# A change to a kernel

A Trainium2 kernel in raw Bass. Each change is traced through the code before it is run; then its result is given, and at the end why.

## The inputs

The reference program's inputs, by name, type and shape:

~~~text
x: float32 [128, 64, 128]
ctx_1024: float32 [128, 64, 128]
L0_attn_Wq: float32 [128, 128]
L0_attn_bq: float32 [128]
L0_attn_Wk: float32 [128, 128]
L0_attn_bk: float32 [128]
L0_attn_Wv: float32 [128, 128]
L0_attn_bv: float32 [128]
L0_ffn_gate_W: float32 [8, 128]
L0_ffn_w1_e: float32 [8, 128, 512]
L0_ffn_w3_e: float32 [8, 128, 512]
L0_ffn_w2_e: float32 [8, 512, 128]
L0_ffn_w1_s: float32 [8, 128, 64]
L0_ffn_w3_s: float32 [8, 128, 64]
L0_ffn_w2_s: float32 [8, 64, 128]
~~~

## The kernel

This version passes the check below. Parts that the changes do not touch are left out, as marked.

~~~python
from contextlib import ExitStack
import concourse.bass as bass
from concourse import mybir
F32 = mybir.dt.float32
F32R = mybir.dt.float32r
BF16 = mybir.dt.bfloat16
I32 = mybir.dt.int32
U32 = mybir.dt.uint32
ACT = mybir.ActivationFunctionType
ALU = mybir.AluOpType
AX = mybir.AxisListType
ds = bass.ds
P = 128
B, S, D = 128, 64, 128
T = B * S
GT = 4
GN = GT * P
NG = T // GN
NT = T // P
GB = GN // S
E, F, K = 8, 512, 2
FC = F // P
NS, FS = 8, 64
# ... lines 24 to 26 left out
Q_SCALE = float(D) ** -0.5
X_SCALE = 1.0 / S
ALPHA = 0.5
assert NS * FS == F and 2 * FC == E and NB % 2 == 0 and NG % 2 == 0 and NT <= 256 and 2 * P <= 256 and NB <= 256
class Done:
    def __init__(self, engine, sem, before=0):
        self.engine, self.sem, self.before, self.n = engine, sem, before, 0
    def add(self, instruction):
        self.n += 1
        return instruction.then_inc(self.sem, 1)
# ... lines 37 to 43 left out
        self.engine, self.sem, self.count = engine, sem, engine.alloc_register(name)
# ... lines 45 to 48 left out
        else:
            self.engine.wait_ge(self.sem, self.engine.snap(self.count))
            self.engine.reg_add(self.count, self.count, 1)
def over(ap, n):
# ... lines 53 to 66 stand in the diff
        x2_rows = nc.dram_tensor("x2_rows", (T, D), F32, kind="Internal").ap()
        x2T_cols = nc.dram_tensor("x2T_cols", (D, T), F32, kind="Internal").ap()
        y_rows = nc.dram_tensor("y_rows", (T * K + NB * P, D), F32, kind="Internal").ap()
        def group_rows(rows, g):
            return rows[ds(g * GN, GN), :].rearrange("(j p) d -> p j d", p=P)
        w_hi = sb("w_hi", [P, E + 1, 2, F], F32R)
        w_lo = sb("w_lo", [P, E + 1, 2, F], F32R)
        w2 = sb("w2", [P, E + 1, F])
        ident = sb("ident", [P, P])
        top_v = sb("top_v", [P, NT, 8])
        top_i = sb("top_i", [P, NT, K])
        gates = sb("gates", [P, K, NT])
        src_tab = sb("src_tab", [P, NB], U32)
        dst_tab = sb("dst_tab", [P, NB], U32)
        w_at = sb("w_at", [P, NB], I32)
        minus_half = sb("minus_half", [P, 2 * GT])
        iota_e = sb("iota_e", [P, E])
        before_m = sb("before_m", [P, P], BF16)
        ones_bf = sb("ones_bf", [P, P], BF16)
        ones_f = sb("ones_f", [P, NT])
        iota_row = sb("iota_row", [P, P], BF16)
        iota_blk = sb("iota_blk", [P, NB], BF16)
        first_slot = sb("first_slot", [P, NB])
        unused_row = sb("unused_row", [P, NB])
        tile_no = sb("tile_no", [P, NT])
        row_code = sb("row_code", [P, K])
        attention(nc, sem, bank, locals())
        x2_all = sb("x2_all", [P, NT, D])
        routing(nc, sem, bank, locals())
# ... lines 96 to 102 stand in the diff
    group_rows, x_rows, ctx_rows = m["group_rows"], m["x_rows"], m["ctx_rows"]
    x2_rows, x2T_cols = m["x2_rows"], m["x2T_cols"]
    w_hi, w_lo, w2, ident = m["w_hi"], m["w_lo"], m["w2"], m["ident"]
    top_v, top_i, minus_half = m["top_v"], m["top_i"], m["minus_half"]
    stack = ExitStack()
    with stack:
        def sb(name, shape, dt=F32):
            return stack.enter_context(nc.sbuf_tensor(name, shape, dt))
        def pair(name, shape, dt=F32):
# ... lines 112 to 131 stand in the diff
        ek = pair("ek", [P, GB, S])
        ev = sb("ev", [P, GB, S])
        qT = pair("qT", [P, GN])
        vn = sb("vn", [P, GB, S])
        v = pair("v", [P, GT, D])
        sc_a = sb("sc_a", [P, GT, P])
        sc_x = sb("sc_x", [P, GT, P])
        y1 = sb("y1", [P, GT, D])
        y2 = sb("y2", [P, GT, D])
        x1 = pair("x1_", [P, GT, D])
        x2 = pair("x2_", [P, GT, D])
        nmax = sb("nmax", [P, GT])
        kvmax = sb("kvmax", [P, 2, GB])
        kvbias = sb("kvbias", [P, 2, GB])
        sums = pair("sums", [P, GT + 2 * GB])
        rsum = pair("rsum", [P, GT + 2 * GB])
        st = pair("st", [P, GT, 6])
        mv = pair("mv", [P, GT, 2])
        ve = pair("ve", [P, GT])
# ... lines 151 to 165 stand in the diff
        def tiles(b):
            return bank[b][:, :].rearrange("p (j n) -> p j n", j=GT)
        def batches(b):
            return bank[b][:, :].rearrange("p (j n) -> p j n", j=GB)
        def later(g, n):
            return not isinstance(g, int) or g >= n
        def steps(engine, step, first, stages, split=None):
            def at_of(j, par, known):
                def at(s):
                    if known is not None and not 0 <= known - s < NG:
                        return None
                    return (j * 2 + par - s, j + (par - s) // 2, (par - s) % 2)
                return at
# ... lines 179 to 185 left out
            for i in range(NG, NG + stages - 1):
                if split and i - NG + first - 1 <= E:
                    split(i - NG + first - 1)
                step(at_of(i // 2, i % 2, i))
        FIRST, STAGES = 6, 6
        assert FIRST - 1 + STAGES - 1 >= E + 1
        PROJECT, SOFTEN, MIX, CROSS, TURN, TOP = range(STAGES)
# ... lines 193 to 207 stand in the diff
                    sp.dma_start(group_rows(x2_rows, g), x2[gp][:, :, :]).then_inc(stored[gp], 16)
                    sp.dma_start(x2T_cols[:, ds(g * GN, GN)], x2T[gp][:, :]).then_inc(stored[gp], 16)
                if now := at(2):
                    g, gj, gp = now
                    if later(g, 2):
                        sp.wait_ge(y_ok[0], g - 1)
                    sp.dma_start(x_res[gp][:, :, :], group_rows(x_rows, g)).then_inc(r_ld[gp], 16)
                if now := at(3):
                    g, gj, gp = now
# ... lines 217 to 222 stand in the diff
                    sp.wait_ge(lo_ok, n - 1)
                if n < E:
                    parts = (m["w1_e"][n], m["w3_e"][n])
                else:
                    parts = (m["w1_s"].rearrange("n d f -> d n f"), m["w3_s"].rearrange("n d f -> d n f"))
                for k, part in enumerate(parts):
                    at = to[:, k, :] if n < E else to[:, k, :].rearrange("d (n f) -> d n f", n=NS)
                    sp.dma_start(at, part).then_inc(w_ld[n % 2], 16)
                rows = m["w2_e"][n] if n < E else m["w2_s"].rearrange("n f d -> (n f) d")
                sp.dma_start(w2[:, n, :].rearrange("p (c d) -> p c d", c=FC),
                              rows.rearrange("(c p) d -> p c d", p=P)).then_inc(w2_ld, 16)
            def prepare(n):
                if n == 0:
                    load(0)
                if n < E:
                    load(n + 1)
            steps(sp, step, FIRST, 7, prepare)
            for par in range(2):
                sp.wait_ge(stored[par], 32 * (NG // 2))
        @block.gpsimd
# ... lines 243 to 255 stand in the diff
            def iota(to, pattern, base, each):
                c.add(nc.gpsimd.iota(to, pattern, base=base, channel_multiplier=each,
                                     allow_small_or_imprecise_dtypes=True))
            c.add(nc.gpsimd.memset(before_m[:, :], 1.0))
# ... lines 260 to 264 left out
            iota(iota_e[:, :], [[1, E]], 0, 0)
# ... lines 266 to 268 left out
            iota(unused_row[:, :], [[P, NB]], T * K + 1, 1)
            iota(tile_no[:, :], [[1, NT]], 0, 0)
            iota(row_code[:, :], [[1, K]], 1, K)
            def normalise(n, g, y, to):
                pool.wait_ge(ve_ok[n], g + 1)
                nc.gpsimd.tensor_tensor(rs[n][:, :], ve[n][:, :], minus_half[:, 0:GT], ALU.pow)
                nc.gpsimd.tensor_tensor(to[:, :, :], y[:, :, :], over(mv[n][:, :, 0], D),
                                        ALU.subtract).then_inc(rs_ok[n], 1)
                pool.wait_ge(rs_ok[n], g + 1)
# ... lines 278 to 293 stand in the diff
                        pool.wait_ge(stored[gp], 32 * gj)
                    normalise(1, g, y2, x2[gp])
            steps(pool, step, FIRST, STAGES)
        @block.tensor
# ... lines 298 to 308 stand in the diff
                return last
            def products(b, lhsT, rhs):
                for t in range(GT):
                    last = nc.tensor.matmul(bank[b][:, t * P:(t + 1) * P], lhsT(t), rhs(t), start=True, stop=True)
                return last
            def two(ap, t):
# ... lines 315 to 351 stand in the diff
                    pe.wait_ge(x2T_ok, g + 1)
                    for t in range(GT):
                        last = nc.tensor.matmul(bank[7][:, t * E:(t + 1) * E], x2T[gp][:, t * P:(t + 1) * P],
                                                gwT[:, :], start=True, stop=True)
# ... lines 356 to 387 stand in the diff
                    if later(g, 1):
                        pe.wait_ge(top_ok, g)
# ... lines 390 to 424 stand in the diff
                project, soften, mix, cross, turn, top = (at(s) for s in range(STAGES))
                if soften:
                    g, gj, gp = soften
                    act.wait_ge(qmax_ok, g + 1)
                    if later(g, 1):
                        act.wait_ge(qT_ps, g)
                    for t in range(GT):
# ... lines 432 to 447 stand in the diff
                    nc.scalar.activation(v[gp][:, :, :].rearrange("p t d -> p (t d)"), bank[0][:, :],
# ... lines 449 to 456 stand in the diff
                    for own in (slice(0, S), slice(S, P)):
                        last = nc.scalar.activation(sc_x[own, :, own], tiles(5)[own, :, own], ACT.Copy, scale=X_SCALE)
# ... lines 459 to 465 stand in the diff
                    act.wait_ge(x2T_ps, g + 1)
                    if later(g, 2):
                        act.wait_ge(stored[gp], 32 * gj)
                    nc.scalar.activation(x2T[gp][:, :], bank[7][:, :], ACT.Copy).then_inc(x2T_ok, 1)
            steps(act, step, FIRST, STAGES, split_hi)
            act.wait_ge(w2_ld, 16 * (E + 1))
        @block.vector
        def _(dve):
# ... lines 474 to 484 stand in the diff
                    last = nc.vector.bn_stats(st[n][:, t, :], y[:, t, :])
                last.then_inc(st_ok[n], 1)
                st_turn[n].wait(g + 1)
                for t in range(GT):
                    last = nc.vector.bn_aggr(mv[n][:, t, :], st[n][:, t, :])
                last.then_inc(mv_ok[n], 1)
                dve.wait_ge(mv_ok[n], g + 1)
# ... lines 492 to 507 stand in the diff
                    for t in range(GT):
                        last = nc.vector.max(vs[:, t, :], bank[7][:, t * E:(t + 1) * E])
                    last.then_inc(vs_ok, 1)
                    vs_turn.wait(g + 1)
                    for t in range(GT):
                        last = nc.vector.max_index(ix[:, t, :], vs[:, t, :], bank[7][:, t * E:(t + 1) * E])
                    last.then_inc(ix_ok, 1)
# ... lines 515 to 567 stand in the diff
    top_v, top_i, gates = m["top_v"], m["top_i"], m["gates"]
    src_tab, dst_tab, w_at = m["src_tab"], m["dst_tab"], m["w_at"]
    stack = ExitStack()
    with stack:
        def sb(name, shape, dt=F32):
            return stack.enter_context(nc.sbuf_tensor(name, shape, dt))
# ... lines 574 to 582 left out
        pick = [sb(f"pick{k}", [P, NT, E]) for k in range(K)]
        both = sb("both", [P, NT, E], BF16)
        cnt = sb("cnt", [P, E])
        cnt_i = [sb(f"cnt_i{n}", [P, E], I32) for n in range(2)]
        padded = sb("padded", [P, E])
        end = sb("end", [P, E])
        start = sb("start", [P, E])
        upto = sb("upto", [P, NT, E])
        pos = [sb(f"pos{n}", [P, NT, E]) for n in range(2)]
# ... lines 592 to 611 left out
        x_ld = sem("r_x_ld")
# ... lines 613 to 647 left out
        def _(sp):
            def step(g, j, par, first):
                if not (first and par == 0):
                    sp.wait_ge(x_lo_ok, g)
                sp.dma_start(x2T[:, :], x2T_cols[:, ds(g * GN, GN)]).then_inc(x_ld, 16)
                sp.dma_start(x2_all[:, ds(g * GT, GT), :], group_rows(x2_rows, g)).then_inc(all_ld, 16)
            groups(sp, step)
        @block.gpsimd
        def _(pool):
            def x_low(g, par):
                pool.wait_ge(x_hi_ok, g + 1)
                nc.gpsimd.tensor_tensor(x_lo[par][:, :], x2T[:, :], x_hi[par][:, :].bitcast(F32),
                                        ALU.subtract).then_inc(x_lo_ok, 1)
            def h_low(n, c):
                pool.wait_ge(h_hi_ok, n + 1)
                nc.gpsimd.tensor_tensor(h_lo[c][:, :], hT[c % 2][:, :], h_hi[c][:, :].bitcast(F32),
                                        ALU.subtract).then_inc(h_lo_ok, 1)
# ... lines 665 to 670 left out
            nc.gpsimd.tensor_tensor(e8[:, :, :], top_v[:, :, :], over(top_v[:, :, 0], 8),
                                    ALU.subtract).then_inc(exp_in, 1)
            x_low(0, 0)
            pool.wait_ge(w2_hi_ok, 1)
            nc.gpsimd.tensor_tensor(w2_lo[:, :], w2[:, SHARED, :], w2_hi[:, :].bitcast(F32),
                                    ALU.subtract).then_inc(w2_lo_ok, 1)
# ... lines 677 to 679 left out
        def _(pe):
# ... lines 681 to 692 left out
            def back(g, early=False):
# ... lines 694 to 696 left out
                for t in range(GT):
                    last = nc.tensor.transpose(bank[7][:, t * P:(t + 1) * P], sT[:, t * P:(t + 1) * P], ident[:, :])
                last.then_inc(s_ps, 1)
# ... lines 700 to 705 left out
            def step(g, j, par, first):
                pe.wait_ge(x_lo_ok, g + 1)
                for c in range(FC):
                    n = g * FC + c
                    for ps, done, k, b in ((g_ps, sg_ok, 0, 0), (u_ps, hT_ok, 1, 2)):
                        if not (first and par == 0 and c < 2):
                            pe.wait_ge(done, n - 1)
# ... lines 713 to 731 left out
        def _(act):
            act.wait_ge(exp_in, 1)
            nc.scalar.activation(e8[:, :, :], e8[:, :, :], ACT.Exp).then_inc(exp_ok, 1)
            def take(g, par):
                act.wait_ge(h_used, (g + 1) * FC)
                nc.scalar.activation(sT[:, :], bank[4 + par][:, :], ACT.Copy).then_inc(sT_ok, 1)
            def x_high(g, par):
                act.wait_ge(x_ld, 16 * (g + 1))
# ... lines 740 to 764 left out
        def _(dve):
# ... lines 766 to 810 left out
            def add(g):
                dve.wait_ge(all_ld, 16 * (g + 1))
                dve.wait_ge(s_ps, g + 1)
                at = x2_all[:, ds(g * GT, GT), :].rearrange("p t d -> p (t d)")
                nc.vector.scalar_tensor_tensor(at, bank[7][:, :], ALPHA / NS, at, ALU.mult,
                                               ALU.add).then_inc(added, 1)
# ... lines 817 to 866 left out
def experts(nc, sem, bank, m):
    w_hi, w_lo, w2, ident = m["w_hi"], m["w_lo"], m["w2"], m["ident"]
    src_tab, dst_tab, w_at = m["src_tab"], m["dst_tab"], m["w_at"]
    x2_rows, y_rows = m["x2_rows"], m["y_rows"]
    stack = ExitStack()
    with stack:
        def sb(name, shape, dt=F32):
            return stack.enter_context(nc.sbuf_tensor(name, shape, dt))
# ... lines 875 to 886 left out
        xT_ps = sem("e_xT_ps")
# ... lines 888 to 896 left out
        y_ok = sem("e_y_ok")
# ... lines 898 to 930 left out
        def _(pe):
# ... lines 932 to 948 left out
            def step(b, j, par, inner=False):
                other = 1 - par
                if inner or b < NB:
                    at = weights_at(at_reg, par)
# ... lines 953 to 960 left out
                if inner or 1 <= b <= NB:
                    pe.wait_ge(h_ok, b)
                    for c in range(FC):
                        last = nc.tensor.transpose(bank[4 + other][:, c * P:(c + 1) * P],
                                                   h[other][:, c * P:(c + 1) * P], ident[:, :])
                    last.then_inc(hT_ps, 1)
                if inner or b < NB:
                    product(bank[2 + par][:, :], x, at * 2 + F).then_inc(u_ps, 1)
                if inner or 2 <= b <= NB + 1:
                    before = weights_at(w2_at_reg, par)
                    pe.wait_ge(hT_ok, b - 1)
                    if inner or b >= 3:
                        pe.wait_ge(y_ok, b - 2)
                    for c in range(FC):
                        last = nc.tensor.matmul(bank[6][:, 0:D], hT[par][:, c * P:(c + 1) * P],
                                                w2[:, :, :].rearrange("p e f -> p (e f)")[:, ds(before + c * D, D)],
                                                start=(c == 0), stop=(c == FC - 1))
                    last.then_inc(y_ps, 1)
# ... lines 979 to 982 left out
        def _(act):
            def x_high(b, par):
                act.wait_ge(xT_ps, b + 1)
                nc.scalar.activation(x_hi[par][:, :], bank[7][:, 0:P], ACT.Copy).then_inc(x_hi_ok, 1)
            x_high(0, 0)
            def step(b, j, par, inner=False):
# ... lines 989 to 996 left out
                if inner or 1 <= b <= NB:
                    act.wait_ge(hT_ps, b)
                    nc.scalar.activation(hT[other][:, :], bank[4 + other][:, :], ACT.Copy).then_inc(hT_ok, 1)
            steps(act, step)
        @block.vector
        def _(dve):
            def stage(b, par):
                nc.vector.tensor_copy(src[par][:, :], src_tab[:, ds(b, 1)]).then_inc(src_ok, 1)
            def take_x(b, par):
                dve.wait_ge(x_hi_ok, b + 1)
                nc.vector.tensor_tensor(x_lo[par][:, :], bank[7][:, 0:P], x_hi[par][:, :].bitcast(F32),
                                        ALU.subtract).then_inc(x_lo_ok, 1)
# ... lines 1009 to 1012 left out
            def step(b, j, par, inner=False):
                other = 1 - par
                if inner or b >= 3:
# ... lines 1016 to 1019 left out
                    nc.vector.tensor_copy(y[other][:, :], bank[6][:, 0:D]).then_inc(y_ok, 1)
# ... lines 1021 to 1024 left out
                if inner or b < NB:
                    dve.wait_ge(sg_ok, b + 1)
                    dve.wait_ge(u_ps, b + 1)
                    nc.vector.tensor_tensor(h[par][:, :], sg[par][:, :], bank[2 + par][:, :],
                                            ALU.mult).then_inc(h_ok, 1)
            steps(dve, step)
def combine(nc, sem, bank, m):
    x2_all, gates, minus_half, y_rows, out_rows = m["x2_all"], m["gates"], m["minus_half"], m["y_rows"], m["out_rows"]
    group_rows = m["group_rows"]
    stack = ExitStack()
    with stack:
        def sb(name, shape, dt=F32):
            return stack.enter_context(nc.sbuf_tensor(name, shape, dt))
        def pair(name, shape):
            return [sb(f"{name}{n}", shape) for n in range(2)]
# ... lines 1040 to 1061 left out
        def later(g, n):
            return not isinstance(g, int) or g >= n
        @block.sync
        def _(sp):
            def load(g, r):
                sp.dma_start(yk[r][:, :, :, :].rearrange("p t k d -> p t (k d)"),
                             both[ds(g * GN, GN), :].rearrange("(t p) d -> p t d", p=P)).then_inc(y_ld[r], 16)
            def store(g, par):
                sp.wait_ge(res_ok, g + 1)
                sp.dma_start(group_rows(out_rows, g), res[par][:, :, :]).then_inc(stored[par], 16)
# ... lines 1072 to 1074 left out
            for g in range(R, 2 * R):
                sp.wait_ge(gated_ok, g - R + 1)
# ... lines 1077 to 1079 left out
            with sp.Fori(2, NG // R) as j:
                for r in range(R):
                    g = j * R + r
                    sp.wait_ge(gated_ok, g - R + 1)
# ... lines 1084 to 1087 left out
            for n in range(2):
                sp.wait_ge(stored[n], 16 * (NG // 2))
        @block.scalar
        def _(act):
            def step(g, j, r):
# ... lines 1093 to 1095 left out
                for k in range(K):
                    for t in range(GT):
                        last = nc.scalar.activation(gated[k][r % 2][:, t, :], yk[r][:, t, k, :], ACT.Copy,
                                                    scale=gates[:, k, ds(g * GT + t, 1)])
                last.then_inc(gated_ok, 1)
            groups(act, step)
        @block.vector
        def _(dve):
            st_turn = Turns(dve, st_ok, "n_f_st", R + 1)
            def step(g, j, r):
# ... lines 1106 to 1109 left out
                if later(g, 2):
                    dve.wait_ge(moved_ok, g - 1)
                dve.wait_ge(part_ok, g + 1)
                nc.vector.tensor_tensor(z[par][:, :, :], part[:, :, :], x2_all[:, ds(g * GT, GT), :],
                                        ALU.add).then_inc(z_ok, 1)
                dve.wait_ge(z_ok, g + 1)
                for t in range(GT):
                    last = nc.vector.bn_stats(st[:, t, :], z[par][:, t, :])
                last.then_inc(st_ok, 1)
                st_turn.wait(g + 1)
                for t in range(GT):
                    last = nc.vector.bn_aggr(mv[par][:, t, :], st[:, t, :])
                last.then_inc(mv_ok, 1)
# ... lines 1123 to 1126 left out
        def _(pool):
            def step(g, j, r):
# ... lines 1129 to 1131 left out
                if later(g, 2):
                    pool.wait_ge(stored[par], 16 * (j * (R // 2) + r // 2))
                nc.gpsimd.tensor_tensor(res[par][:, :, :], z[par][:, :, :], over(mv[par][:, :, 0], D),
                                        ALU.subtract).then_inc(moved_ok, 1)
                pool.wait_ge(moved_ok, g + 1)
# ... lines 1137 to 1143 stand in the diff
    import concourse.bacc as _bacc
    from concourse import mybir as _mybir
# ... lines 1146 to 1153 stand in the diff
    decoder(nc, *args, out)
    r = _run(nc, [arrays], core_ids=[0])
    return r.results[0]["out_0_dram"]
~~~

## The check

Each version is built for the chip and then run in the instruction-level simulator with its race detector on. The run must end, and the outputs must be finite and agree with the reference within bounds. A version can fail by a data race, a semaphore race, a deadlock, NaN or inf, wrong values, a read of memory that it has not written, or a refusal by the build. The simulator fills memory that was never written with NaN and refuses most reads of bytes that still belong to an earlier tile. The race detector takes semaphore waits and drains, with what follows from them, as order. Queue order serves between TensorE's matmuls and transposes, except in the row-tile case below; on another engine it does not order a compute instruction's write after an earlier compute instruction's read, whatever the distance. It also counts as data races, when nothing orders them, two engines on one PSUM bank and 32-partition quadrant, reads included; two matmuls from different row tiles of one tiling mode into one bank and quadrant; and two Pool instructions in which different Q7 cores both read or both write the same 16 partitions, the cores being counted from each operand's start partition. A wait on an engine's compute instruction covers its earlier compute instructions. Most reads of SBUF or PSUM bytes last written under another tensor's name are refused, padding included.

## Change 1, to the kernel above

~~~diff
--- before.py
+++ after.py
@@ -53,14 +53,17 @@
     return ap.unsqueeze(2).broadcast_to([ap.shape[0], ap.shape[1], n])
 def across(ap, n):
     return ap.unsqueeze(1).broadcast_to([ap.shape[0], n, ap.shape[1]])
-def decoder(nc, x, ctx, wq, bq, wk, bk, wv, bv, gate_w, w1_e, w3_e, w2_e, w1_s, w3_s, w2_s, out):
+def decoder(nc, x, xT, ctx, ctxT, wqT, bq, wkT, bk, wvT, bv, gwT_in, w1_e, w3_e, w2_e, w1_s, w3_s, w2_s, out):
     stack = ExitStack()
     with stack:
         def sb(name, shape, dt=F32):
             return stack.enter_context(nc.sbuf_tensor(name, shape, dt))
         def sem(name):
             return stack.enter_context(nc.semaphore(name))
-        bank = [stack.enter_context(nc.psum_tensor(f"bank{i}", [P, 512], F32)) for i in range(8)]
+        low = [stack.enter_context(nc.psum_tensor(f"bank{i}", [P, 512], F32)) for i in range(2)]
+        kv_bank = stack.enter_context(nc.psum_tensor("bank23", [P, 2, 512], F32))
+        high = [stack.enter_context(nc.psum_tensor(f"bank{i}", [P, 512], F32)) for i in range(4, 8)]
+        bank = [*low, kv_bank[:, 0, :], kv_bank[:, 1, :], *high]
         x_rows = x.rearrange("b s d -> (b s) d")
         ctx_rows = ctx.rearrange("b s d -> (b s) d")
         out_rows = out.rearrange("b s d -> (b s) d")
@@ -96,7 +99,8 @@
         experts(nc, sem, bank, locals())
         combine(nc, sem, bank, locals())
 def attention(nc, sem, bank, m):
-    bk, bv, bq, gate_w = m["bk"], m["bv"], m["bq"], m["gate_w"]
+    bk, bv, bq = m["bk"], m["bv"], m["bq"]
+    xT_cols, ctxT_cols, kv_bank = m["xT"], m["ctxT"], m["kv_bank"]
     iota_e, before_m, ones_bf, ones_f = m["iota_e"], m["before_m"], m["ones_bf"], m["ones_f"]
     iota_row, iota_blk, first_slot = m["iota_row"], m["iota_blk"], m["first_slot"]
     unused_row, tile_no, row_code = m["unused_row"], m["tile_no"], m["row_code"]
@@ -112,20 +116,20 @@
             return [sb(f"{name}{n}", shape, dt) for n in range(2)]
         def sems(names):
             return [sem(n) for n in names.split()]
-        w_raw = sb("w_raw", [P, 3, D])
-        gw_raw = sb("gw_raw", [E, D])
         wT = sb("wT", [P, 3, D])
         gwT = sb("gwT", [P, E])
-        bq_row = sb("bq_row", [1, GT, D])
-        ones_row = sb("ones_row", [1, P])
+        bq_two = sb("bq_two", [2, GT * D])
+        bq_hi = sb("bq_hi", [2, GT * D], F32R)
+        bq_lo = sb("bq_lo", [2, GT * D])
+        bq_hl = sb("bq_hl", [P, GT * D], F32R)
+        ones_two = sb("ones_two", [P, P], F32R)
         bkv = sb("bkv", [P, 2])
         mask_a = sb("mask_a", [P, P])
-        x_in = pair("x_in", [P, GT, D])
+        xT_in = pair("xT_in", [P, GN])
+        cT_in = pair("cT_in", [P, GN])
         x_res = pair("x_res", [P, GT, D])
         c_in = pair("c_in", [P, GT, D])
         w_in = pair("w_in", [P, 2, F])
-        xT = sb("xT", [P, GN])
-        cT = sb("cT", [P, GN])
         x1T = sb("x1T", [P, GN])
         x2T = pair("x2T", [P, GN])
         eq = sb("eq", [P, GT, D])
@@ -151,15 +155,14 @@
         rs = pair("rs", [P, GT])
         vs = sb("vs", [P, GT, 8])
         ix = sb("ix", [P, GT, 8], U32)
-        small_in, bias_in, consts, wT_ps, wT_ok, hi_ok, lo_ok, w2_ld = sems(
-            "small_in bias_in consts wT_ps wT_ok hi_ok lo_ok w2_ld")
+        small_in, bias_in, bkv_in, consts, bhi_ok, blo_ok, bhl_ok, hi_ok, lo_ok, w2_ld = sems(
+            "small_in bias_in bkv_in consts bhi_ok blo_ok bhl_ok hi_ok lo_ok w2_ld")
         x_ld, r_ld, c_ld, w_ld, stored = (sems(f"{n}0 {n}1") for n in ("x_ld", "r_ld", "c_ld", "w_ld", "stored"))
-        xT_ps, xT_ok, q_ps, k_ps, v_ps, qmax_ok, kmax_ok, vmax_ok, kbias_ok, vbias_ok = sems(
-            "xT_ps xT_ok q_ps k_ps v_ps qmax_ok kmax_ok vmax_ok kbias_ok vbias_ok")
-        eq_ok, ek_ok, ev_ok, rsum_ok, vn_ok, qT_ps, qT_ok, vT_ps, v_ok = sems(
-            "eq_ok ek_ok ev_ok rsum_ok vn_ok qT_ps qT_ok vT_ps v_ok")
-        sa_ps, sa_ok, o1_ps, cT_ps, cT_ok, x1T_ps, x1T_ok, sx_ps, sx_ok, o2_ps = sems(
-            "sa_ps sa_ok o1_ps cT_ps cT_ok x1T_ps x1T_ok sx_ps sx_ok o2_ps")
+        q_ps, k_ps, kv_ps, qmax_ok, kvmax_ok, kvbias_ok = sems("q_ps k_ps kv_ps qmax_ok kvmax_ok kvbias_ok")
+        eq_ok, ek_ok, ev_ok, rk_ok, rv_ok, rq_ok, vn_ok, kn_ok, qT_ps, qT_ok, vT_ps, v_ok = sems(
+            "eq_ok ek_ok ev_ok rk_ok rv_ok rq_ok vn_ok kn_ok qT_ps qT_ok vT_ps v_ok")
+        sa_ps, sa_ok, o1_ps, x1T_ps, x1T_ok, sx_ps, sx_ok, o2_ps = sems(
+            "sa_ps sa_ok o1_ps x1T_ps x1T_ok sx_ps sx_ok o2_ps")
         y_ok, st_ok, mv_ok, ve_ok, rs_ok, xn_ok = (
             sems(f"{n}1 {n}2") for n in ("y_ok", "st_ok", "mv_ok", "ve_ok", "rs_ok", "xn_ok"))
         x2T_ps, x2T_ok, l_ps, vs_ok, ix_ok, top_ok = sems("x2T_ps x2T_ok l_ps vs_ok ix_ok top_ok")
@@ -193,15 +196,15 @@
         block = stack.enter_context(nc.Block())
         @block.sync
         def _(sp):
-            for n, w in enumerate((m["wq"], m["wk"], m["wv"])):
-                sp.dma_start(w_raw[:, n, :], w).then_inc(small_in, 16)
-            sp.dma_start(gw_raw[:, :], gate_w).then_inc(small_in, 16)
+            for n, w in enumerate((m["wqT"], m["wkT"], m["wvT"])):
+                sp.dma_start(wT[:, n, :], w).then_inc(small_in, 16)
+            sp.dma_start(gwT[:, :], m["gwT_in"]).then_inc(small_in, 16)
             def step(at):
                 if now := at(0):
                     g, gj, gp = now
                     if later(g, 2):
-                        sp.wait_ge(xT_ps, g - 1)
-                    sp.dma_start(x_in[gp][:, :, :], group_rows(x_rows, g)).then_inc(x_ld[gp], 16)
+                        sp.wait_ge(kv_ps, g - 1)
+                    sp.dma_start(xT_in[gp][:, :], xT_cols[:, ds(g * GN, GN)]).then_inc(x_ld[gp], 16)
                 if now := at(6):
                     g, gj, gp = now
                     sp.wait_ge(x2T_ok, g + 1)
@@ -217,6 +220,7 @@
                     if later(g, 2):
                         sp.wait_ge(o2_ps, g - 1)
                     sp.dma_start(c_in[gp][:, :, :], group_rows(ctx_rows, g)).then_inc(c_ld[gp], 16)
+                    sp.dma_start(cT_in[gp][:, :], ctxT_cols[:, ds(g * GN, GN)]).then_inc(c_ld[gp], 16)
             def load(n):
                 to = w_in[n % 2]
                 if n >= 2:
@@ -243,13 +247,15 @@
         def _(pool):
             c = Done(pool, consts)
             c.add(nc.gpsimd.memset(ident[:, :], 0.0))
-            c.add(nc.gpsimd.memset(ones_row[:, :], 1.0))
+            c.add(nc.gpsimd.memset(bq_hl[:, :].bitcast(F32), 0.0))
+            c.add(nc.gpsimd.memset(ones_two[:, :].bitcast(F32), 0.0))
             c.add(nc.gpsimd.memset(minus_half[:, :], -0.5))
             c.add(nc.gpsimd.memset(sc_x[:, :, :], 0.0))
             c.add(nc.gpsimd.memset(mask_a[:, :], 0.0))
             c.wait()
             c.link(nc.gpsimd.memset(mask_a[0:S, 0:S], Q_SCALE))
             c.link(nc.gpsimd.memset(mask_a[S:P, S:P], Q_SCALE))
+            c.add(nc.gpsimd.memset(ones_two[0:2, :].bitcast(F32), 1.0))
             c.add(nc.gpsimd.affine_select(out=ident[:, :], in_=ident[:, :], compare_op=ALU.not_equal, fill=1.0,
                                           base=0, pattern=[[-1, P]], channel_multiplier=1))
             assert c.n == N_CONSTS
@@ -278,16 +284,21 @@
                 nc.gpsimd.tensor_tensor(to[:, :, :], to[:, :, :], over(rs[n][:, :], D),
                                         ALU.mult).then_inc(xn_ok[n], 1)
             def step(at):
+                if now := at(SOFTEN):
+                    g, gj, gp = now
+                    pool.wait_ge(rk_ok, g + 1)
+                    nc.gpsimd.tensor_tensor(ek[gp][:, :, :], ek[gp][:, :, :], over(rsum[gp][:, GT:GT + GB], S),
+                                            ALU.mult).then_inc(kn_ok, 1)
+                    pool.wait_ge(rv_ok, g + 1)
+                    if later(g, 1):
+                        pool.wait_ge(vT_ps, g)
+                    nc.gpsimd.tensor_tensor(vn[:, :, :], ev[:, :, :], over(rsum[gp][:, GT + GB:], S),
+                                            ALU.mult).then_inc(vn_ok, 1)
                 if now := at(MIX):
                     g, gj, gp = now
                     if later(g, 2):
                         pool.wait_ge(y_ok[1], g - 1)
                     normalise(0, g, y1, x1[gp])
-                if now := at(SOFTEN):
-                    g, gj, gp = now
-                    pool.wait_ge(rsum_ok, g + 1)
-                    nc.gpsimd.tensor_tensor(vn[:, :, :], ev[:, :, :], over(rsum[gp][:, GT + GB:], S),
-                                            ALU.mult).then_inc(vn_ok, 1)
                 if now := at(CROSS):
                     g, gj, gp = now
                     if later(g, 2):
@@ -298,11 +309,7 @@
         def _(pe):
             pe.wait_ge(small_in, 16 * 4)
             pe.wait_ge(consts, N_CONSTS)
-            for n in range(3):
-                nc.tensor.transpose(bank[0][:, n * D:(n + 1) * D], w_raw[:, n, :], ident[:, :])
-            nc.tensor.transpose(bank[0][:, 3 * D:3 * D + E], gw_raw[:, :], ident[0:E, 0:E]).then_inc(wT_ps, 1)
-            pe.wait_ge(wT_ok, 1)
-            pe.wait_ge(bias_in, 16 * 3)
+            pe.wait_ge(bhl_ok, 1)
             def transposes(b, of):
                 for t in range(GT):
                     last = nc.tensor.transpose(bank[b][:, t * P:(t + 1) * P], of(t), ident[:, :])
@@ -315,37 +322,14 @@
                 return ap[:, 2 * t:2 * t + 2, :].rearrange("p a s -> p (a s)")
             def step(at):
                 project, soften, mix, cross, turn, top = (at(s) for s in range(STAGES))
-                if project:
-                    g, gj, gp = project
-                    pe.wait_ge(x_ld[gp], 16 * (gj + 1))
-                    if mix:
-                        pe.wait_ge(qT_ok, g - 1)
-                    elif soften:
-                        pe.wait_ge(xT_ok, g)
-                    transposes(0, lambda t: x_in[gp][:, t, :]).then_inc(xT_ps, 1)
-                if cross:
-                    g, gj, gp = cross
-                    pe.wait_ge(c_ld[gp], 16 * (gj + 1))
-                    if later(g, 1):
-                        pe.wait_ge(sx_ok, g)
-                    transposes(5, lambda t: c_in[gp][:, t, :]).then_inc(cT_ps, 1)
                 if mix:
                     g, gj, gp = mix
                     pe.wait_ge(qT_ok, g + 1)
+                    pe.wait_ge(kn_ok, g + 1)
                     if later(g, 1):
                         pe.wait_ge(y_ok[0], g)
                     products(4, lambda t: two(ek[gp], t), lambda t: qT[gp][:, t * P:(t + 1) * P]).then_inc(sa_ps, 1)
-                if cross:
-                    g, gj, gp = cross
-                    pe.wait_ge(xn_ok[0], g + 1)
-                    if later(g, 1):
-                        pe.wait_ge(y_ok[1], g)
-                    transposes(6, lambda t: x1[gp][:, t, :]).then_inc(x1T_ps, 1)
-                if mix:
-                    g, gj, gp = mix
                     pe.wait_ge(vn_ok, g + 1)
-                    if project:
-                        pe.wait_ge(xT_ok, g + 3)
                     transposes(0, lambda t: two(vn, t)).then_inc(vT_ps, 1)
                 if top:
                     g, gj, gp = top
@@ -356,32 +340,29 @@
                     last.then_inc(l_ps, 1)
                 if cross:
                     g, gj, gp = cross
-                    pe.wait_ge(cT_ok, g + 1)
-                    pe.wait_ge(x1T_ok, g + 1)
-                    products(5, lambda t: cT[:, t * P:(t + 1) * P],
-                             lambda t: x1T[:, t * P:(t + 1) * P]).then_inc(sx_ps, 1)
-                if mix:
-                    g, gj, gp = mix
-                    pe.wait_ge(v_ok, g + 1)
-                    pe.wait_ge(sa_ok, g + 1)
-                    products(4, lambda t: sc_a[:, t, :], lambda t: v[gp][:, t, :]).then_inc(o1_ps, 1)
-                if project:
-                    g, gj, gp = project
-                    pe.wait_ge(xT_ok, g + 1)
-                    if soften:
-                        pe.wait_ge(eq_ok, g)
-                    nc.tensor.matmul(bank[1][:, :], ones_row[:, :], bq_row[:, :, :].rearrange("a j d -> a (j d)"),
-                                     start=True, stop=False)
-                    for t in range(GT):
-                        last = nc.tensor.matmul(bank[1][:, t * P:(t + 1) * P], xT[:, t * P:(t + 1) * P],
-                                                wT[:, 0, :], start=False, stop=(t == GT - 1))
-                    last.then_inc(q_ps, 1)
+                    pe.wait_ge(xn_ok[0], g + 1)
+                    if later(g, 1):
+                        pe.wait_ge(y_ok[1], g)
+                    transposes(6, lambda t: x1[gp][:, t, :]).then_inc(x1T_ps, 1)
                 if soften:
                     g, gj, gp = soften
                     pe.wait_ge(eq_ok, g + 1)
                     if mix:
                         pe.wait_ge(v_ok, g)
                     transposes(0, lambda t: eq[:, t, :]).then_inc(qT_ps, 1)
+                if mix:
+                    g, gj, gp = mix
+                    pe.wait_ge(v_ok, g + 1)
+                    pe.wait_ge(sa_ok, g + 1)
+                    products(4, lambda t: sc_a[:, t, :], lambda t: v[gp][:, t, :]).then_inc(o1_ps, 1)
+                if cross:
+                    g, gj, gp = cross
+                    pe.wait_ge(c_ld[gp], 32 * (gj + 1))
+                    pe.wait_ge(x1T_ok, g + 1)
+                    if later(g, 1):
+                        pe.wait_ge(sx_ok, g)
+                    products(5, lambda t: cT_in[gp][:, t * P:(t + 1) * P],
+                             lambda t: x1T[:, t * P:(t + 1) * P]).then_inc(sx_ps, 1)
                 if turn:
                     g, gj, gp = turn
                     pe.wait_ge(xn_ok[1], g + 1)
@@ -390,35 +371,44 @@
                     transposes(7, lambda t: x2[gp][:, t, :]).then_inc(x2T_ps, 1)
                 if project:
                     g, gj, gp = project
-                    if later(g, 1):
+                    pe.wait_ge(x_ld[gp], 16 * (gj + 1))
+                    if soften:
                         pe.wait_ge(ek_ok, g)
-                    nc.tensor.matmul(bank[2][:, :], wT[:, 1, :], xT[:, :], start=True, stop=True).then_inc(k_ps, 1)
+                    nc.tensor.matmul(bank[2], wT[:, 1, :], xT_in[gp][:, :], start=True, stop=True).then_inc(k_ps, 1)
                 if cross:
                     g, gj, gp = cross
                     pe.wait_ge(sx_ok, g + 1)
                     products(6, lambda t: sc_x[:, t, :], lambda t: c_in[gp][:, t, :]).then_inc(o2_ps, 1)
                 if project:
                     g, gj, gp = project
-                    if later(g, 1):
+                    if soften:
                         pe.wait_ge(ev_ok, g)
-                    nc.tensor.matmul(bank[3][:, :], wT[:, 2, :], xT[:, :], start=True, stop=True).then_inc(v_ps, 1)
+                    nc.tensor.matmul(bank[3], wT[:, 2, :], xT_in[gp][:, :], start=True, stop=True).then_inc(kv_ps, 1)
+                if project:
+                    g, gj, gp = project
+                    if soften:
+                        pe.wait_ge(eq_ok, g)
+                    nc.tensor.matmul(bank[1][:, :], ones_two[:, :], bq_hl[:, :], start=True, stop=False)
+                    for t in range(GT):
+                        last = nc.tensor.matmul(bank[1][:, t * P:(t + 1) * P], xT_in[gp][:, t * P:(t + 1) * P],
+                                                wT[:, 0, :], start=False, stop=(t == GT - 1))
+                    last.then_inc(q_ps, 1)
             steps(pe, step, FIRST, STAGES)
         @block.scalar
         def _(act):
-            act.dma_start(bq_row[:, :, :], bq.rearrange("(a b n) -> a b n", a=1, b=1).broadcast_to([1, GT, D])
-                          ).then_inc(bias_in, 16)
-            act.dma_start(bkv[:, 0:1], bk.rearrange("(n a) -> n a", a=1)).then_inc(bias_in, 16)
-            act.dma_start(bkv[:, 1:2], bv.rearrange("(n a) -> n a", a=1)).then_inc(bias_in, 16)
-            act.wait_ge(wT_ps, 1)
-            nc.scalar.activation(wT[:, :, :].rearrange("p a d -> p (a d)"), bank[0][:, 0:3 * D], ACT.Copy)
-            nc.scalar.activation(gwT[:, :], bank[0][:, 3 * D:3 * D + E], ACT.Copy).then_inc(wT_ok, 1)
+            act.dma_start(bq_two[:, :].rearrange("a (j d) -> a j d", j=GT),
+                          bq.rearrange("(a b n) -> a b n", a=1, b=1).broadcast_to([2, GT, D])).then_inc(bias_in, 16)
+            act.dma_start(bkv[:, 0:1], bk.rearrange("(n a) -> n a", a=1)).then_inc(bkv_in, 16)
+            act.dma_start(bkv[:, 1:2], bv.rearrange("(n a) -> n a", a=1)).then_inc(bkv_in, 16)
+            act.wait_ge(bias_in, 16)
+            nc.scalar.activation(bq_hi[:, :], bq_two[:, :], ACT.Copy).then_inc(bhi_ok, 1)
             def split_hi(n):
                 act.wait_ge(w_ld[n % 2], 32 * (n // 2 + 1))
                 nc.scalar.activation(w_hi[:, n, :, :], w_in[n % 2][:, :, :], ACT.Copy).then_inc(hi_ok, 1)
             def exps(n, e, gp):
                 for b in range(GB):
                     col = GT + n * GB + b
-                    last = nc.scalar.activation(e[:, b, :], batches(2 + n)[:, b, :], ACT.Exp,
+                    last = nc.scalar.activation(e[:, b, :], kv_bank[:, n, :].rearrange("p (j n) -> p j n", j=GB)[:, b, :], ACT.Exp,
                                                 bias=kvbias[:, n, b:b + 1], accum_out=sums[gp][:, col:col + 1])
                 return last
             def step(at):
@@ -432,16 +422,6 @@
                         last = nc.scalar.activation(eq[:, t, :], tiles(1)[:, t, :], ACT.Exp, bias=nmax[:, t:t + 1],
                                                     accum_out=sums[gp][:, t:t + 1])
                     last.then_inc(eq_ok, 1)
-                if project:
-                    g, gj, gp = project
-                    act.wait_ge(xT_ps, g + 1)
-                    nc.scalar.activation(xT[:, :], bank[0][:, :], ACT.Copy).then_inc(xT_ok, 1)
-                if cross:
-                    g, gj, gp = cross
-                    act.wait_ge(cT_ps, g + 1)
-                    nc.scalar.activation(cT[:, :], bank[5][:, :], ACT.Copy).then_inc(cT_ok, 1)
-                    act.wait_ge(x1T_ps, g + 1)
-                    nc.scalar.activation(x1T[:, :], bank[6][:, :], ACT.Copy).then_inc(x1T_ok, 1)
                 if mix:
                     g, gj, gp = mix
                     act.wait_ge(vT_ps, g + 1)
@@ -449,8 +429,16 @@
                                          ACT.Copy).then_inc(v_ok, 1)
                 if soften:
                     g, gj, gp = soften
-                    act.wait_ge(kbias_ok, g + 1)
+                    act.wait_ge(kvbias_ok, g + 1)
                     exps(0, ek[gp], gp).then_inc(ek_ok, 1)
+                if cross:
+                    g, gj, gp = cross
+                    act.wait_ge(x1T_ps, g + 1)
+                    nc.scalar.activation(x1T[:, :], bank[6][:, :], ACT.Copy).then_inc(x1T_ok, 1)
+                if soften:
+                    g, gj, gp = soften
+                    act.wait_ge(qT_ps, g + 1)
+                    nc.scalar.activation(qT[gp][:, :], bank[0][:, :], ACT.Copy).then_inc(qT_ok, 1)
                 if cross:
                     g, gj, gp = cross
                     act.wait_ge(sx_ps, g + 1)
@@ -459,7 +447,8 @@
                     last.then_inc(sx_ok, 1)
                 if soften:
                     g, gj, gp = soften
-                    act.wait_ge(vbias_ok, g + 1)
+                    if later(g, 1):
+                        act.wait_ge(vn_ok, g)
                     exps(1, ev, gp).then_inc(ev_ok, 1)
                 if turn:
                     g, gj, gp = turn
@@ -474,11 +463,6 @@
             st_turn = [Turns(dve, st_ok[n], f"n_st{n}", 5 - n) for n in range(2)]
             l_turn = Turns(dve, l_ps, "n_l", 2)
             vs_turn = Turns(dve, vs_ok, "n_vs", 2)
-            def bias(n, g, done, ok):
-                dve.wait_ge(done, g + 1)
-                nc.vector.scalar_tensor_tensor(kvbias[:, n, :], kvmax[:, n, :], bkv[:, n:n + 1],
-                                               bkv[:, n:n + 1].broadcast_to([P, GB]),
-                                               ALU.subtract, ALU.add).then_inc(ok, 1)
             def stats(n, g, y):
                 dve.wait_ge(y_ok[n], g + 1)
                 for t in range(GT):
@@ -492,16 +476,23 @@
                 nc.vector.tensor_scalar(ve[n][:, :], mv[n][:, :, 1], EPS, None, ALU.add).then_inc(ve_ok[n], 1)
             def step(at):
                 project, soften, mix, cross, turn, top = (at(s) for s in range(STAGES))
+                if soften:
+                    g, gj, gp = soften
+                    dve.wait_ge(kv_ps, g + 1)
+                    nc.vector.reduce_max(kvmax[:, :, :].rearrange("p a b -> p (a b)"),
+                                         kv_bank[:, :, :].rearrange("p a (b s) -> p (a b) s", s=S),
+                                         AX.X, negate=True).then_inc(kvmax_ok, 1)
+                    dve.wait_ge(kvmax_ok, g + 1)
+                    for n in range(2):
+                        last = nc.vector.scalar_tensor_tensor(kvbias[:, n, :], kvmax[:, n, :], bkv[:, n:n + 1],
+                                                              bkv[:, n:n + 1].broadcast_to([P, GB]),
+                                                              ALU.subtract, ALU.add)
+                    last.then_inc(kvbias_ok, 1)
                 if mix:
                     g, gj, gp = mix
                     dve.wait_ge(sa_ps, g + 1)
                     nc.vector.tensor_tensor(sc_a[:, :, :], tiles(4), across(mask_a[:, :], GT),
                                             ALU.mult).then_inc(sa_ok, 1)
-                if soften:
-                    g, gj, gp = soften
-                    dve.wait_ge(v_ps, g + 1)
-                    nc.vector.reduce_max(kvmax[:, 1, :], batches(3), AX.X, negate=True).then_inc(vmax_ok, 1)
-                    bias(1, g, vmax_ok, vbias_ok)
                 if top:
                     g, gj, gp = top
                     l_turn.wait(g + 1)
@@ -515,53 +506,56 @@
                     dve.wait_ge(ix_ok, g + 1)
                     nc.vector.tensor_copy(top_v[:, ds(g * GT, GT), :], vs[:, :, :])
                     nc.vector.tensor_copy(top_i[:, ds(g * GT, GT), :], ix[:, :, 0:K]).then_inc(top_ok, 1)
+                if soften:
+                    g, gj, gp = soften
+                    dve.wait_ge(eq_ok, g + 1)
+                    nc.vector.reciprocal(rsum[gp][:, 0:GT], sums[gp][:, 0:GT]).then_inc(rq_ok, 1)
+                    dve.wait_ge(ek_ok, g + 1)
+                    nc.vector.reciprocal(rsum[gp][:, GT:GT + GB], sums[gp][:, GT:GT + GB]).then_inc(rk_ok, 1)
                 if mix:
                     g, gj, gp = mix
                     dve.wait_ge(o1_ps, g + 1)
                     dve.wait_ge(r_ld[gp], 16 * (gj + 1))
+                    dve.wait_ge(rq_ok, g + 1)
                     if later(g, 1):
                         dve.wait_ge(xn_ok[0], g)
                     for t in range(GT):
                         last = nc.vector.scalar_tensor_tensor(y1[:, t, :], tiles(4)[:, t, :], rsum[gp][:, t:t + 1],
                                                               x_res[gp][:, t, :], ALU.mult, ALU.add)
                     last.then_inc(y_ok[0], 1)
-                if mix:
-                    g, gj, gp = mix
                     stats(0, g, y1)
-                if project:
-                    g, gj, gp = project
-                    dve.wait_ge(q_ps, g + 1)
-                    nc.vector.reduce_max(nmax[:, :], tiles(1), AX.X, negate=True).then_inc(qmax_ok, 1)
                 if soften:
                     g, gj, gp = soften
                     dve.wait_ge(ev_ok, g + 1)
-                    nc.vector.reciprocal(rsum[gp][:, :], sums[gp][:, :]).then_inc(rsum_ok, 1)
-                    dve.wait_ge(rsum_ok, g + 1)
-                    dve.wait_ge(qT_ps, g + 1)
-                    nc.vector.tensor_tensor(qT[gp][:, :].rearrange("p (b s) -> p b s", b=GB), batches(0),
-                                            over(rsum[gp][:, GT:GT + GB], S), ALU.mult).then_inc(qT_ok, 1)
-                if project:
-                    g, gj, gp = project
-                    dve.wait_ge(k_ps, g + 1)
-                    nc.vector.reduce_max(kvmax[:, 0, :], batches(2), AX.X, negate=True).then_inc(kmax_ok, 1)
+                    nc.vector.reciprocal(rsum[gp][:, GT + GB:], sums[gp][:, GT + GB:]).then_inc(rv_ok, 1)
                 if cross:
                     g, gj, gp = cross
                     dve.wait_ge(o2_ps, g + 1)
                     if later(g, 1):
                         dve.wait_ge(xn_ok[1], g)
                     nc.vector.tensor_tensor(y2[:, :, :], tiles(6), x1[gp][:, :, :], ALU.add).then_inc(y_ok[1], 1)
+                    stats(1, g, y2)
                 if project:
                     g, gj, gp = project
-                    bias(0, g, kmax_ok, kbias_ok)
-                if cross:
-                    g, gj, gp = cross
-                    stats(1, g, y2)
+                    if soften:
+                        dve.wait_ge(eq_ok, g)
+                    dve.wait_ge(q_ps, g + 1)
+                    nc.vector.reduce_max(nmax[:, :], tiles(1), AX.X, negate=True).then_inc(qmax_ok, 1)
             def split_lo(n):
                 dve.wait_ge(hi_ok, n + 1)
                 nc.vector.tensor_tensor(w_lo[:, n, :, :], w_in[n % 2][:, :, :], w_hi[:, n, :, :].bitcast(F32),
                                         ALU.subtract).then_inc(lo_ok, 1)
+            dve.wait_ge(bhi_ok, 1)
+            nc.vector.tensor_tensor(bq_lo[:, :], bq_two[:, :], bq_hi[:, :].bitcast(F32), ALU.subtract).then_inc(blo_ok, 1)
+            dve.wait_ge(consts, N_CONSTS)
+            dve.wait_ge(blo_ok, 1)
+            nc.vector.tensor_scalar(bq_lo[:, :], bq_lo[:, :], ident[0:2, 1:2], None, ALU.mult).then_inc(blo_ok, 1)
+            dve.wait_ge(blo_ok, 2)
+            nc.vector.scalar_tensor_tensor(bq_hl[0:2, :], bq_hi[:, :].bitcast(F32), ident[0:2, 0:1], bq_lo[:, :],
+                                           ALU.mult, ALU.add).then_inc(bhl_ok, 1)
+            dve.wait_ge(bkv_in, 32)
             steps(dve, step, FIRST, STAGES, split_lo)
-N_CONSTS = 8
+N_CONSTS = 10
 def routing(nc, sem, bank, m):
     w_hi, w_lo, w2, ident = m["w_hi"], m["w_lo"], m["w2"], m["ident"]
     x2_all, x2_rows, x2T_cols, group_rows = m["x2_all"], m["x2_rows"], m["x2T_cols"], m["group_rows"]
@@ -1137,7 +1131,9 @@
                 nc.gpsimd.tensor_tensor(res[par][:, :, :], res[par][:, :, :], over(rs[par][:, :], D),
                                         ALU.mult).then_inc(res_ok, 1)
             groups(pool, step)
-_INS = ["x", "ctx_1024", "L0_attn_Wq", "L0_attn_bq", "L0_attn_Wk", "L0_attn_bk", "L0_attn_Wv", "L0_attn_bv",
+_TOKENS_LAST = {"xT": "x", "ctxT": "ctx_1024"}
+_TRANSPOSED = ("L0_attn_Wq", "L0_attn_Wk", "L0_attn_Wv", "L0_ffn_gate_W")
+_INS = ["x", "xT", "ctx_1024", "ctxT", "L0_attn_Wq", "L0_attn_bq", "L0_attn_Wk", "L0_attn_bk", "L0_attn_Wv", "L0_attn_bv",
         "L0_ffn_gate_W", "L0_ffn_w1_e", "L0_ffn_w3_e", "L0_ffn_w2_e", "L0_ffn_w1_s", "L0_ffn_w3_s", "L0_ffn_w2_s"]
 def kernel(**inputs):
     import numpy as _np
@@ -1146,8 +1142,12 @@
     from concourse.bass_utils import run_bass_kernel_spmd as _run
     nc = _bacc.Bacc("TRN2", target_bir_lowering=False, num_devices=1)
     arrays, args = {}, []
+    def laid_out(name):
+        if name in _TOKENS_LAST:
+            return inputs[_TOKENS_LAST[name]].reshape(T, D).T
+        return inputs[name].T if name in _TRANSPOSED else inputs[name]
     for name in _INS:
-        a = _np.ascontiguousarray(inputs[name])
+        a = _np.ascontiguousarray(laid_out(name))
         arrays[f"in_{name}_dram"] = a
         args.append(nc.dram_tensor(f"in_{name}_dram", a.shape, _mybir.dt.from_np(a.dtype), kind="ExternalInput").ap())
     out = nc.dram_tensor("out_0_dram", (B, S, D), _mybir.dt.float32, kind="ExternalOutput").ap()
~~~

### Trace

1. Hunks, in order.
   - `decoder` takes `xT`, `ctxT`, `wqT`, `wkT`, `wvT`, `gwT_in`; PSUM banks 2 and 3 become one tensor `bank23`.
   - Attention drops `w_raw`, `gw_raw`, `bq_row`, `ones_row`, `x_in`, `xT`, `cT`; adds `bq_two`, `bq_hi`, `bq_lo`, `bq_hl`, `ones_two`, `xT_in`, `cT_in`.
   - Semaphores: `kv_ps`, `kvmax_ok`, `kvbias_ok`, `rk_ok`, `rv_ok`, `rq_ok`, `kn_ok`, `bkv_in`, `bhi_ok`, `blo_ok` and `bhl_ok` arrive.
   - SP loads weights into `wT`/`gwT`, loads `xT_in` behind `kv_ps`, and loads `cT_in` on `c_ld`.
   - Pool: two constant memsets replace one, a third is added, and `ek` is normalised in place.
   - PE: input transposes go, the order changes, and Q moves to the end of the step.
   - ACT: `qT` copied from bank 0; `exps` reads `kv_bank`.
   - DVE: one max over two banks, split reciprocals, bias split; `N_CONSTS = 10`.
   - Host: transposed inputs.

2. Arguments. `_INS` runs x, xT, ctx, ctxT, Wq, bq, Wk, bk, Wv, bv, gate, then the expert weights; the signature has the same order. `laid_out("xT")` gives [128, 8192], sliced `ds(g * GN, GN)` with GN = 512. `gwT_in` is [D, E], matching `gwT`. Closed.

3. Banks. Two low, one of two banks and four high make eight. `bank[2]` is an access pattern, and the printed later users slice it with `[:, :]`. `"p a (b s) -> p (a b) s"` merges steps 512 and 64 with counts 2 and 8, giving 16 runs of 64; one VectorE instruction spans two banks, which the Trainium skill allows on trn2. Closed on the printed lines.

4. Constants. Before: five adds, two links and the `affine_select` made 8. Now: six adds, two links, the `ones_two[0:2]` memset and the select make 10. That memset follows `c.wait()`, so the zeroing of the same rows precedes it.

5. Q bias. ACT waits `bias_in` 16 and writes `bq_hi`; DVE waits `bhi_ok`, then `consts`. `ident[0:2, 1:2]` is (0, 1), so `bq_lo` keeps row 1. `ident[0:2, 0:1]` is (1, 0), so `bq_hl` row 0 is the high part and row 1 the low part. Rows 2 to 127 were zeroed under the same name. `blo_ok` reaches 1, then 2, with a wait after each. PE waits `bhl_ok` and `consts`. The two `bkv` loads are awaited at 32 in total. The values hold.

6. K/V path. At step i, PE writes K(i) after `ek_ok` ≥ i and V(i) after `ev_ok` ≥ i. DVE at step i+1 waits `kv_ps` ≥ i+1, reduces both banks, then writes `kvbias`. Could `kvbias` be overwritten while ACT reads it? `kv_ps` for i sits behind `ev_ok` for i-1, the last read of the old bias, so no. ACT reads banks 2 and 3 only after `kvbias_ok`, when the DVE reduction is over.

7. `ek`, `vn`, `ev`, `rsum`, `qT`. Pool scales `ek[gp]` after `rk_ok`, and PE's score product waits `kn_ok`. ACT rewrites `ek[gp]` for group i-1 after waiting `vT_ps` for i-2, which is behind the score product of i-3, the last reader. The same wait covers `qT[gp]`. `ev` is guarded by `vn_ok` ≥ g and `vn` by `vT_ps` ≥ g. For `rsum`, DVE has waited `sa_ps` and `o1_ps` for i-2, behind Pool's reads for i-3. No hole here.

8. Bank 0 alternates `vn` transposes, the ACT copy to `v`, `eq` transposes, and the ACT copy to `qT`. PE waits `v_ok` ≥ g before the `eq` transposes and `qT_ok` ≥ g+1 before the next `vn` ones. Bank 6 takes the x1 transposes, then the `sx_ok`-guarded products after `x1T_ok`; closed.

9. Deadlock. At step i PE first needs `kn_ok` and `vn_ok` for i-2, which Pool signals in its step i-1 after DVE's reciprocals of step i-1. DVE's `rv` at step i needs `ev_ok`(i-1), which needs `sx_ps`(i-3), from PE's earlier part of step i. PE's K, V and Q then need `ek_ok`, `ev_ok` and `eq_ok` of i-1. All edges go back in time; no cycle appears.

10. `xT_in` reuse. SP writes it with
   `sp.wait_ge(kv_ps, g - 1)`
   `sp.dma_start(xT_in[gp][:, :], xT_cols[:, ds(g * GN, GN)])`.
   Its readers on PE, in issue order, are K (`bank[2]`), V (`bank[3]`, `.then_inc(kv_ps, 1)`), and then four Q matmuls whose `lhsT` is `xT_in[gp][:, t * P:(t + 1) * P]`, signalling `q_ps`. Does `kv_ps` cover Q? It is attached to V and covers what precedes V; Q follows it.
   - g = 2: SP waits `kv_ps` ≥ 1, met by V(0). Slot 0 is then written while Q(0), the bias matmul and four reads of `xT_in[0]`, may still be pending.
   - g = 3: `kv_ps` ≥ 2, met by V(1); Q(1) reads slot 1, and it waits `eq_ok` ≥ 1 first.
   - g = 8: `kv_ps` ≥ 7, met by V(6); Q(6) still reads slot 0.

11. Could another SP wait order it? At g = 8 SP's previous step waited `x2T_ok` for group 1, `y_ok[0]` for about group 3, and `o2_ps` for about group 2. Those come from PE work no later than that of step 5, while Q(6) is in PE step 6. The `lo_ok` waits sit in `load`, whose early steps cannot name Q(0) before g = 2 from the printed lines, and they pertain to weight splitting only. Before the change, `xT_ps` marked the last read of `x_in`, since Q read the copy `xT`; now Q reads the DMA destination itself. DMA queues have no order against TensorE except by semaphore, so write and read are unordered.

12. `cT_in` and `c_in` are read by the products of banks 5 and 6; SP waits `o2_ps` ≥ g-1, whose product follows both, and PE waits `c_ld` at 32 × (gj+1) for two DMAs. Correct there, unlike `xT_in`.

13. Weighing. Values, counts, banks and waits elsewhere close. The uncovered read of `xT_in` by Q recurs for every group from 2 on and needs no special schedule for the detector to see it. A build objection to the float32r memsets through `bitcast(F32)` remains a small possibility. The forecast is a data race between SP's load of `xT_in[gp]` for group g and the Q matmuls of group g-2.

Verdict before the run: it fails with a data race (chance of passing: 6 in 100).

### Result

The version failed with a data race.

~~~text
RaceCondition: Single-core race (core 0)
WRITE(xT_in0) without proper synchronization with prior op READ(xT_in0) which is PE instruction #4, but this WRITE is only synchronized with PE instructions through #2. The current op is SDMA packets on HWDGE queue of SP (qSPDynamicHW) engines 0,1,2,3,4,5,6,7,8,9,10,11,12,13,14,15 (#12 on engine 0).
Prior Instruction I-429 :  PE Matmult out=[dt.float32@bank1_set:[[512, 128], [1, 128]]] in=[dt.float32@wT_set:[[384, 128], [1, 128]], dt.float32@xT_in0_set:[[512, 128], [1, 128]]] start_tensor_calc=False stop_tensor_calc=False tile_size=(128, 128) tile_position=(0, 0) 
Current Instruction I-65 :  SP DMACopy wait:S[kv_ps]>=1 out=[dt.float32@xT_in0_set:[[512, 128], [1, 512]]] in=[dt.float32@in_xT_dram_set+1024:[[8192, 128], [1, 512]]] queue=qSPDynamicHW mode=Copy oob_is_err=True cce_op=AluOpType.bypass single_packet=False ant_dge_precooked=True  update:S[x_ld0]+=16
~~~

## Trying a fix

Step 10 found it. The message's write to `xT_in0` waits `kv_ps` >= 1, which covers PE through #2, V(0); the unordered read is PE #4, a Q matmul after the bias matmul #3. `q_ps`, on the last Q matmul, covers K, V and Q.

~~~diff
--- before.py
+++ after.py
@@ -204,5 +204,5 @@
                     g, gj, gp = now
                     if later(g, 2):
-                        sp.wait_ge(kv_ps, g - 1)
+                        sp.wait_ge(q_ps, g - 1)
                     sp.dma_start(xT_in[gp][:, :], xT_cols[:, ds(g * GN, GN)]).then_inc(x_ld[gp], 16)
                 if now := at(6):
~~~

`q_ps` >= g - 1 means that the last reader of slot `gp`, Q of group g - 2, has ended, so every overwrite is ordered. Q(g - 2) belongs to an earlier step and needs no load of group g, so no cycle forms. No count or tensor changes. The printed reuses of `cT_in`, `ek`, `qT`, `rsum` and the banks close. A later fault or a wrong value hidden by the early stop is the remaining risk, and a modest one. Chance of passing: 88 in 100.

The patched version passed the check.

The passing run confirms that `q_ps` orders the refill; the patched version was not run on a chip. The patch cures the fault with just the order needed. It gives up the overlap of that load with the bias and Q matmuls two groups back, and keeps the direct reads of `xT_in`. No other printed guard needs the same mend: `cT_in` and `c_in` wait `o2_ps`, behind both their readers.

## Why change 1 failed

The rule that decides the case is the check's: a wait on an engine's compute instruction covers that instruction and its earlier compute instructions, never its later ones. A refill must therefore be ordered after the last reader.

Before the change Q read the copy `xT`, and `xT_ps` came after the last read of the DMA destination `x_in`, so the guard was complete.

The Trainium skill's overview says that the engines run in parallel and synchronise only through semaphores, so a chip may also read group 2's tokens in Q(0). How often was not run.

The trace in hindsight. Step 10 decided it: it put the `kv_ps` signal before Q's reads and named g = 2, `kv_ps` ≥ 1 and slot 0, as the message does.

Step 7 is false in part: "DVE has waited `sa_ps` and `o1_ps` for i-2". The `rq_ok` and `rk_ok` reciprocals stand before the `o1_ps` wait. `sa_ps` alone covers Pool's reads there, through `kn_ok`; only the `rv_ok` reciprocal follows both.

Step 11's remark that the early `lo_ok` waits "cannot name Q(0) before g = 2" rested on left-out lines of `steps`; the message bears it out for that load. Its ground, that these waits "pertain to weight splitting only", is false: `split_lo` runs on DVE behind the `q_ps` waits of earlier steps, so a `lo_ok` wait also orders those Q reads. Step 13's "for every group from 2 on" is therefore not shown for the groups just after 2, whose loads such a wait may cover; the message shows g = 2.

The float32r doubt of step 13 is settled, since the version was built and ran. The patched version differs only in the wait, so the deadlock and bank closures hold in the simulator.

To carry over. When a change makes more instructions read a DMA-filled buffer directly instead of an on-chip copy, find the last reader in issue order and check that the refill is ordered after it: by a wait on a semaphore attached to it or to a later compute instruction or explicit drain of that engine, or by a wait on another engine's instruction that itself comes after such a wait.
